# A change to a kernel

A Trainium2 kernel in raw Bass. Each change is traced through the code before it is run; then its result is given, and at the end why.

## The inputs

The reference program's inputs, by name, type and shape:

~~~text
x: float32 [8, 64, 256]
ctx_1024: float32 [8, 1024, 256]
mask_BxSxS2_ik1: int32 [8, 64, 1024]
L0_xattn_w_q: float32 [256, 256]
L0_xattn_w_k: float32 [256, 256]
L0_xattn_w_v: float32 [256, 256]
L0_xattn_w_o: float32 [256, 256]
L0_xattn_b_q: float32 [256]
L0_xattn_b_k: float32 [256]
L0_xattn_b_v: float32 [256]
L0_xattn_b_o: float32 [256]
L0_attn_log_dt: float32 [256, 1]
L0_attn_inv_w_real: float32 [256, 16]
L0_attn_w_imaginary: float32 [256, 16]
L0_attn_B: float32 [256, 16, 2]
L0_attn_P: float32 [1, 256, 16, 2]
L0_attn_C: float32 [256, 16, 2]
L0_attn_D: float32 [256]
L0_ffn_keys: float32 [16, 256]
L0_ffn_w1: float32 [16, 1024, 256]
L0_ffn_b1: float32 [16, 1024]
L0_ffn_w2: float32 [16, 256, 1024]
L0_ffn_b2: float32 [16, 256]
L0_ffn_rw: float32 [16, 256]
L0_ffn_rb: float32 [16]
L1_xattn_gamma: float32 [256]
L1_xattn_beta: float32 [256]
L1_attn_W_in: float32 [1024, 256]
L1_attn_W_out: float32 [256, 512]
L1_attn_W_sB: float32 [16, 512]
L1_attn_W_sC: float32 [16, 512]
L1_attn_W_sD1: float32 [128, 512]
L1_attn_W_sD2: float32 [512, 128]
L1_attn_conv_w: float32 [512, 1, 4]
L1_attn_conv_b: float32 [512]
L1_attn_A_param: float32 [512, 16]
L1_attn_D_param: float32 [512]
L1_ffn_gate_w: float32 [8, 256]
L1_ffn_wg: float32 [8, 128, 256]
L1_ffn_wu: float32 [8, 128, 256]
L1_ffn_wd: float32 [8, 256, 128]
L1_ffn_sg: float32 [128, 256]
L1_ffn_su: float32 [128, 256]
L1_ffn_sd: float32 [256, 128]
~~~

## The kernel

This version passes the check below. Parts that the changes do not touch are left out, as marked.

~~~python
from contextlib import ExitStack
import concourse.bass as bass
import numpy as np
from concourse import mybir
F32 = mybir.dt.float32
F32R = mybir.dt.float32r
I32 = mybir.dt.int32
ACT = mybir.ActivationFunctionType
ALU = mybir.AluOpType
AX = mybir.AxisListType
P = 128
B, S, D = 8, 64, 256
KEYS = 1024
TOK = B * S
TC = TOK // P
DC = D // P
KC = KEYS // P
HEADS, DH = 16, 16
HPC = HEADS // DC
PAIRS, PAIR_W = HPC // 2, 2 * DH
EPS = 1e-5
NSTATE, MODES = 16, 5
E0, TOP0, F0 = 16, 4, 1024
FC = F0 // P
E1, TOP1 = 9, 2
ROUTED1 = E1 - 1
DI, DISCR, KER = 512, 128, 4
CC = DI // P
NEG = -9000000000000000.0
EW = 2 * DC * F0
UNITS = FC
# ... lines 32 to 38 stand in the diff
GROUPS = NSTATE // GS
FB = 3
LAYERS = 6
Q_BANKS, FIRST_BANKS = (2, 3, 5, 6), (4, 7)
KEYS_AT, VALUES_AT, NEXT_KEYS_AT = (0, 2), (1, 3, 5, 7), (4, 6)
EARLY = 2
UNITS1 = CC * GROUPS
HELD_BANKS, Y_BANK, GATE_BANK, B_BANKS, C_BANK = (0, 2), 2, 3, (6, 3), 7
EARLY_IN = 1
X1_BANKS = (4, 5)
UP_BANKS, DOWN_BANKS, TURN_BANK = (0, 1, 7), (4, 5), 6
EARLY_BANKS, ROUTE_BANKS = (7, 6, 7, 7), (7, 6, 7, 6)
LOGIT_BANKS, SQUARE_BANK = (2, 4, 5, 0), 1
STACKS = D // 64
STAGE_AT, PHASE_AT, PLAN_END = 51 * 1024, 83 * 1024, 207 * 1024
def columns(widths):
    at, out = 0, {}
    for name, width in widths:
        out[name] = (at, at + width)
        at += width
    return out, at
FIRST, FIRST_W = columns([("wq", DC * 2 * D), ("bq", STACKS), ("wk", DC * D), ("bk", DC), ("wv", DC * D)])
TABLE, TABLE_W = columns([
    ("ident", P), ("quad", 4), ("pick", PAIR_W), ("before0", E0 * E0),
    ("before1", ROUTED1 * ROUTED1), ("ar", MODES), ("ai", MODES), ("cr", MODES), ("ci", MODES),
    ("alpha", B * MODES), ("beta", B * MODES), ("ones", P), ("minus_half", TC), ("minus_one", DC * MODES)])
LATER, LATER_W = columns([
    ("wo", DC * D), ("log_dt", DC), ("inv_w", DC * NSTATE), ("w_im", DC * NSTATE), ("B", DC * NSTATE * 2),
    ("P", DC * NSTATE * 2), ("C", DC * NSTATE * 2), ("D", DC), ("keys", DC * E0), ("rw", DC * E0),
    ("b1", E0 * FC), ("w_in", DC * 2 * DI), ("w_sbc", CC * 2 * NSTATE), ("w_sd1", CC * DISCR), ("w_sd2", DI),
    ("conv_w", CC * KER), ("conv_b", CC), ("a_param", CC * NSTATE), ("d_param", CC), ("w_out", CC * D),
    ("gate_w", DC * ROUTED1)])
ROWS, ROWS_W = columns([("bv", D), ("bo", D), ("gamma", D), ("beta", D), ("rb", E0)])
def part(tile, layout, name):
    a, b = layout[name]
    return tile[:, a:b]
class Order:
    def __init__(self, eng, sem):
        self.eng, self.sem, self.count = eng, sem, 0
    def mark(self, ins):
        self.count += 1
        ins.then_inc(self.sem, 1)
    def settle(self):
        self.eng.wait_ge(self.sem, self.count)
    def step(self, ins):
        self.mark(ins)
        self.settle()
def over(ap, n, axis):
    ap = ap.unsqueeze(axis)
    shape = list(ap.shape)
    shape[axis] = n
    return ap.broadcast_to(shape)
def build(nc, d, out):
    ctx = ExitStack()
    with ctx:
        names = set()
        def sem(name):
            assert name not in names
            names.add(name)
            return ctx.enter_context(nc.semaphore(name))
        base = -(-nc.sbuf_base // 64) * 64
        place = {"common": base, "stage": base + STAGE_AT, "phase": base + PHASE_AT}
# ... lines 101 to 162 left out
        y_tile = [sb("phase", f"y_tile{k}", [P, D]) for k in range(YB)]
# ... lines 164 to 182 left out
        hot_meta = sb("phase", "hot_meta", [P, HOT, 1 + E0])
        over_gate = sb("phase", "over_gate", [P, OVER])
        spare = sb("phase", "spare", [P, TILES])
        token_f = sb("phase", "token_f", [P, TILES])
        token = sb("phase", "token", [P, TILES], I32)
# ... lines 188 to 190 left out
        x_rows = sb("phase", "x_rows", [P, TILES - HOT, XW])
        hot = [sb("phase", f"hot{i}", [P, TC, P]) for i in range(HOT)]
# ... lines 193 to 201 left out
        zero = sb("common", "zero", [P, TILES * XW // Z_PARTS])
# ... lines 203 to 218 left out
        x_slots = nc.dram_tensor("x_slots", (TILES * P, XW), F32, kind="Internal").ap()
# ... lines 220 to 231 left out
        probsT2.append(sb("phase", "probsT21", [P, KC, P]))
        place["phase"] = top
        place["stage"] = base + STAGE_AT
        Bbc = sb("phase", "Bbc", [P, NSTATE, TOK])
        Cbc = sb("phase", "Cbc", [P, NSTATE, TOK])
        a_pad = sb("phase", "a_pad", [P, CC, B, S + KER - 1])
        aT = sb("phase", "aT", [P, CC, TOK])
        gT = sb("phase", "gT", [P, CC, TOK])
        delta = sb("phase", "delta", [P, CC, TOK])
        drive = sb("phase", "drive", [P, CC, TOK])
        conv_acc = sb("phase", "conv_acc", [P, CC, TOK])
        gated_sum = sb("phase", "gated_sum", [P, TOK])
        bc = sb("stage", "bc", [4 * NSTATE, TOK], F32R)
        two_hot = sb("stage", "two_hot", [4 * NSTATE, 2 * NSTATE], F32R)
        lowT = sb("stage", "lowT", [P, TOK])
        acc = lowT
        inject = [sb("stage", f"inject{k}", [P, GS, TOK]) for k in range(2)]
        shown = [sb("stage", f"shown{k}", [P, GS, TOK]) for k in range(2)]
        wf = [sb("phase", f"wf{k}", [P, 3 * D]) for k in range(FB)]
        place["phase"] = top
        f_hi = [sb("phase", f"f_hi{k}", [P, 3 * D], F32R) for k in range(FB)]
        f_lo = [sb("phase", f"f_lo{k}", [P, 3 * D], F32R) for k in range(FB)]
        x1_hi = sb("phase", "x1_hi", [P, DC, TOK], F32R)
        x1_lo = sb("phase", "x1_lo", [P, DC, TOK], F32R)
        act_f = [sb("phase", f"act_f{k}", [P, TOK]) for k in range(FB)]
        hid_f = [sb("phase", f"hid_f{k}", [P, TOK]) for k in range(FB)]
        hid_hi = [sb("phase", f"hid_hi{k}", [P, TOK], F32R) for k in range(FB)]
        hid_lo = [sb("phase", f"hid_lo{k}", [P, TOK], F32R) for k in range(FB)]
        logits1 = sb("phase", "logits1", [P, TC, ROUTED1])
        above1 = sb("phase", "above1", [P, TC, ROUTED1, ROUTED1])
        tied1 = sb("phase", "tied1", [P, TC, ROUTED1, ROUTED1])
        rank1 = sb("phase", "rank1", [P, TC, ROUTED1])
        best1 = sb("phase", "best1", [P, TC])
        gate1 = sb("phase", "gate1", [P, TC, E1])
        banks = ctx.enter_context(nc.psum_tensor("banks", [P, 8, 512], F32))
        def pb(i):
            return banks[:, i, :] if isinstance(i, int) else banks[:, bass.ds(i, 1), :].rearrange("p a n -> p (a n)")
        def two(i):
            return banks[:, 2 * i:2 * i + 2, :].rearrange("p a n -> p (a n)")
        loaded = {n: sem("loaded_" + n) for n in ("x", "first", "table", "later", "rows", "b2")}
        ctx_loaded = sem("ctx_loaded")
        raw_loaded = [sem(f"raw_loaded{k}") for k in range(WB)]
        stored = sem("stored")
        dve_step, pool_step = sem("dve_step"), sem("pool_step")
        stats_ready, moments_ready, var_ready, rstd_ready, xn_ready = (
            sem(n) for n in ("stats_ready", "moments_ready", "var_ready", "rstd_ready", "xn_ready"))
        pair_var_ready, pair_rstd_ready = sem("pair_var_ready"), sem("pair_rstd_ready")
        xt_done, xt0_ready, xt1_ready = sem("xt_done"), sem("xt0_ready"), sem("xt1_ready")
        q_done, q_hi_ready, q_lo_ready, heads_ready = sem("q_done"), sem("q_hi_ready"), sem("q_lo_ready"), sem("heads_ready")
        w_hi_ready, w_lo_ready, ctx_hi_ready, ctx_lo_ready = (
            sem(n) for n in ("w_hi_ready", "w_lo_ready", "ctx_hi_ready", "ctx_lo_ready"))
        proj_done, k_hi_ready, piece_taken = sem("proj_done"), sem("k_hi_ready"), sem("piece_taken")
        scores_done, raw_max, max_ready, exp_done = sem("scores_done"), sem("raw_max"), sem("max_ready"), sem("exp_done")
        t_done, pt0_ready, pt1_ready = sem("t_done"), sem("pt0_ready"), sem("pt1_ready")
        quarter_done, masked_ready, attn_ready = sem("quarter_done"), sem("masked_ready"), sem("attn_ready")
        inverted, diag_ready, spread_taken, tile_added = (
            sem(n) for n in ("inverted", "diag_ready", "spread_taken", "tile_added"))
        out_done, x_updated = sem("out_done"), sem("x_updated")
        s4_norm = sem("s4_norm")
        s4_exp, taps_ready = sem("s4_exp"), sem("taps_ready")
        conv_ready, silu_ready, back_done = sem("conv_ready"), sem("silu_ready"), sem("back_done")
        zeroed, sel_ready, counted, slots_ready, scattered = (
# ... lines 294 to 300 stand in the diff
        gate_turned, gateT_ready, bias_done = (sem(n) for n in ("gate_turned", "gateT_ready", "bias_done"))
        up_done, gelu_done, down_done = sem("up_done"), sem("gelu_done"), sem("down_done")
        mask_loaded = sem("mask_loaded")
        ctxT2_loaded, ctxN2_loaded, wf_loaded = raw_loaded[1:], rows_loaded + [zeroed], [loaded[n] for n in ("x", "first", "table")]
        maskneg_ready, scores2_done, max2_ready, exp2_done = (
            sem(n) for n in ("maskneg_ready", "scores2_done", "max2_ready", "exp2_done"))
        turned2, left2_ready, right2_ready, mixed_done = (sem(n) for n in ("turned2", "left2_ready", "right2_ready", "mixed_done"))
        mixed_taken = sem("mixed_taken")
        early_turned, early_ready = sem("early_turned"), sem("early_ready")
        expa_ready, pads_ready, ag_done, a_ready, g_ready = (sem(n) for n in ("expa_ready", "pads_ready", "ag_done", "a_ready", "g_ready"))
        conv1_ready, a_silu, bc_done, bc_ready = (sem(n) for n in ("conv1_ready", "a_silu", "bc_done", "bc_ready"))
        low_done, low_ready, step_done, abs_ready, soft_ready, drive_ready = (
            sem(n) for n in ("low_done", "low_ready", "step_done", "abs_ready", "soft_ready", "drive_ready"))
        soft_taken, relu_ready, cut_ready = (sem(n) for n in ("soft_taken", "relu_ready", "cut_ready"))
        Bbc_done, Cbc_done = (sem(n) for n in ("Bbc_done", "Cbc_done"))
        Bbc_ready = [sem(f"Bbc{s}_ready") for s in range(GS)]
        Cbc_ready = [sem(f"Cbc{s}_ready") for s in range(GS)]
        decay_ready, inject_ready, scanned, shown_ready, shown_used, y_ready, gated_ready = (
            sem(n) for n in ("decay_ready", "inject_ready", "scanned", "shown_ready", "shown_used", "y_ready", "gated_ready"))
        gates_done = sem("gates_done")
        bc_hi_ready, two_hot_ready, first_tap, exp_soft, projected = (
            sem(n) for n in ("bc_hi_ready", "two_hot_ready", "first_tap", "exp_soft", "projected"))
        out1_done = sem("out1_done")
        logits1_done, centred1, gate1_exp, gate1_ready = (sem(n) for n in ("logits1_done", "centred1", "gate1_exp", "gate1_ready"))
        f_hi_ready, f_lo_ready, x1_hi_ready, x1_lo_ready, gu_done, gu_free, silu1_ready, hid_ready = (
            sem(n) for n in ("f_hi_ready", "f_lo_ready", "x1_hi_ready", "x1_lo_ready", "gu_done", "gu_free", "silu1_ready", "hid_ready"))
        hid_hi_ready, hid_lo_ready, down1_done, combined1 = (
            sem(n) for n in ("hid_hi_ready", "hid_lo_ready", "down1_done", "combined1"))
        def starts(m):
            return delta[:, m, :].rearrange("p (b s) -> p b s", b=B)[:, :, 0:1]
        def raw_loads(k):
            return 16 * len(range(k, TILES, WB))
        def norm_of(k, t):
            return TC * (k - 1) + t + 1
        def piece_at(b, step, last=False):
            return 8 * b + (3 + step - sum(last and step > at for at in NEXT_KEYS_AT))
        block = ctx.enter_context(nc.Block())
        @block.sync
        def _(sp):
            sp.dma_start(X[:], d["x"].rearrange("(c p) n -> p c n", p=P)).then_inc(loaded["x"], 16)
            sp.dma_start(table[:], d["table"]).then_inc(loaded["table"], 16)
            sp.dma_start(first[:], d["first"]).then_inc(loaded["first"], 16)
            sp.dma_start(ctx_raw[:], d["ctxT"][0]).then_inc(ctx_loaded, 16)
            sp.dma_start(rows[:], d["rows"]).then_inc(loaded["rows"], 16)
            sp.dma_start(later[:], d["later"]).then_inc(loaded["later"], 16)
            sp.dma_start(b2[:], d["b2"]).then_inc(loaded["b2"], 16)
            with sp.Fori(0, B - 1) as n:
                sp.wait_ge(ctx_lo_ready, DC * n + DC)
                sp.dma_start(ctx_raw[:], d["ctxT"][bass.ds(n + 1, 1)].rearrange("a p c n -> p (a c) n")).then_inc(ctx_loaded, 16)
            def expert(i):
                if i < E0:
                    of = d["w0"][i]
                else:
                    if i == E0:
                        sp.wait_ge(slots_ready, 2)
                    e = sp.value_load(owner[0:1, i - E0:i - E0 + 1], min_val=0, max_val=E0 - 1)
                    of = d["w0"][bass.ds(e, 1)].rearrange("a p n -> p (a n)")
                sp.dma_start(raw[i % WB][:], of).then_inc(raw_loaded[i % WB], 16)
            def context_T(p):
                sp.dma_start(ctxT2[p][:], d["ctxT"][2 * p:2 * p + 2].rearrange("b p c n -> p b c n"))\
                    .then_inc(ctxT2_loaded[p], 16)
            def context_N(p):
# ... lines 363 to 380 left out
            sp.wait_ge(down_done, UNITS)
# ... lines 382 to 384 left out
            for k, (a, b) in enumerate(zip(X_PIECES, X_PIECES[1:])):
                if k == 1:
                    sp.dma_start(hot_meta[:], by_row[:, 0:HOT, D:XW]).then_inc(rows_loaded[1], 16)
                sp.dma_start(x_rows[:, a - HOT:b - HOT, :], by_row[:, a:b, :]).then_inc(rows_loaded[k], 16)
            for i in range(TILES):
                sp.wait_ge(down_done, UNITS * (i + 1))
                if i and i + WB < TILES:
                    expert(i + WB)
                if i >= TILES - WB and i < TILES - 1:
                    p, normal = divmod(i - (TILES - WB), 2)
                    (context_N if normal else context_T)(p)
            sp.wait_ge(y_added, 16 * TILES)
# ... lines 397 to 415 left out
        def _(pool):
# ... lines 417 to 558 left out
                        tt(s4l[k][:, :, c, :], over(Z[k][:, :, c], B, 1),
                           part(table, TABLE, name).rearrange("p (l m) -> p l m", l=B), mul)
                tt(s4l[0][:], s4l[0][:], s4l[1][:], add)
                for m in range(1, MODES):
                    tt(s4l[0][:, :, :, 0], s4l[0][:, :, :, 0], s4l[0][:, :, :, m], add)
                order.step(nc.gpsimd.tensor_copy(taps[:], s4l[0][:, :, :, 0]))
                nc.gpsimd.tensor_tensor(taps[:, 0, :], taps[:, 0, :], part(later, LATER, "D"), add).then_inc(taps_ready, 1)
            pool.wait_ge(loaded["table"], 16)
            for t in range(TC):
                rstd_of(1, t)
            for j, n in enumerate(("wk", "wv")):
                pool.wait_ge(w_hi_ready, j + 1)
                nc.gpsimd.tensor_tensor(w_kv[j][1][:], part(first, FIRST, n).rearrange("p (c n) -> p c n", c=DC),
                                        w_kv[j][0][:].bitcast(F32), ALU.subtract).then_inc(w_lo_ready, 1)
            context_low(0, 0)
            split_heads(0)
            taps_parts = filter_taps()
            next(taps_parts)
            context_low(1, 1)
            diagonals(0, 0)
            split_heads(1)
            next(taps_parts)
            for b in range(1, B - 1):
                diagonals(b - 1, 1)
                next(taps_parts)
                context_low(b + 1, (b + 1) % 2)
                diagonals(b, 0)
                split_heads(b + 1)
            diagonals(B - 2, 1)
            next(taps_parts)
            for _ in taps_parts:
                pass
            for t in range(TC - 1):
                rstd_of(2, t)
            diagonals(B - 1, 0)
            diagonals(B - 1, 1)
            rstd_of(2, TC - 1)
            pool.wait_ge(x_updated, 1)
            nc.gpsimd.memset(zero[:], 0.0).then_inc(pads_ready, 1)
            keys3 = part(later, LATER, "keys").rearrange("p (c e) -> p c e", c=DC)
            rw3 = part(later, LATER, "rw").rearrange("p (c e) -> p c e", c=DC)
            order.step(nc.gpsimd.tensor_tensor(key_sum[:], keys3, keys3, ALU.add))
            nc.gpsimd.tensor_tensor(key_sum[:], key_sum[:], rw3, ALU.add).then_inc(keys_ready, 1)
            order.step(nc.gpsimd.tensor_tensor(key_sq[:], keys3, keys3, ALU.mult))
            nc.gpsimd.tensor_scalar(key_sq[:], key_sq[:], -1.0, 0.0, ALU.mult, ALU.add).then_inc(keys_ready, 1)
            for t in range(TC):
                rstd_of(3, t)
            pool.wait_ge(zeroed, 32)
            pool.wait_ge(slots_ready, 1)
            pool.wait_ge(gate_ready, 1)
            for t in range(TC):
                for j in range(TOP0):
                    k = TOP0 * t + j
                    nc.gpsimd.indirect_dma_start(x_slots, bass.IndirectOffsetOnAxis(slots[:, k:k + 1], 0), x_ext[:, t, :], None)\
                        .then_inc(scattered, 16)
            def mask_term(p):
                pool.wait_ge(mask_loaded, 16 * TC)
                nc.gpsimd.tensor_scalar(mask[p][:].bitcast(F32), mask[p][:], 0, NEG * 16, ALU.is_equal, ALU.mult)\
                    .then_inc(maskneg_ready, 1)
            def rstd_of_pair(p):
                pool.wait_ge(pair_var_ready, p + 1)
# ... lines 620 to 626 stand in the diff
                                             compute_op=ALU.add).then_inc(y_added, 16)
            for i in range(TILES):
                add_rows(i)
                if i < TC:
                    mask_term(i)
            for t in range(TC):
                rstd_of(4, t)
            for p in range(TC):
                rstd_of_pair(p)
                rstd_of(5, p)
            pool.wait_ge(x_updated, 4)
            nc.gpsimd.memset(a_pad[:, :, :, 0:KER - 1], 0.0).then_inc(pads_ready, 1)
            def injected(m):
                for g in range(GROUPS):
                    n = GROUPS * m + g
                    if m == 0:
                        for ready in Bbc_ready:
                            pool.wait_ge(ready, g + 1)
                    if g == 0:
                        pool.wait_ge(drive_ready, m + 1)
                    if n >= 2:
                        pool.wait_ge(scanned, n - 1)
                    nc.gpsimd.tensor_tensor(inject[g % 2][:], Bbc[:, GS * g:GS * (g + 1), :],
                                            over(drive[:, m, :], GS, 1), ALU.mult).then_inc(inject_ready, 1)
                    if g == GROUPS // 2 and m + 1 < CC:
                        step_end(m + 1)
            def step_end(m):
                pool.wait_ge(soft_ready, CC)
                pool.wait_ge(relu_ready, CC)
                nc.gpsimd.tensor_tensor(delta[:, m, :], delta[:, m, :], drive[:, m, :], ALU.add).then_inc(soft_taken, 1)
                pool.wait_ge(soft_taken, m + 1)
                nc.gpsimd.tensor_tensor(drive[:, m, :], delta[:, m, :], aT[:, m, :], ALU.mult).then_inc(drive_ready, 1)
                pool.wait_ge(drive_ready, m + 1)
                nc.gpsimd.memset(starts(m), 0.0).then_inc(cut_ready, 1)
            pool.wait_ge(a_silu, CC)
            for m in range(CC):
                injected(m)
            def split_low1(n):
                for k in range(FB):
                    pool.wait_ge(f_hi_ready, FB * n + (k + 1))
                    nc.gpsimd.tensor_tensor(f_lo[k][:], wf[k][:], f_hi[k][:].bitcast(F32), ALU.subtract).then_inc(f_lo_ready, 1)
            for t in range(TC):
                rstd_of(6, t)
            split_low1(0)
            with pool.Fori(1, E1 // FB) as n:
                split_low1(n)
        @block.scalar
        def _(act):
            def transposed(k):
                act.wait_ge(xt_done, 2 * k - 1)
                nc.scalar.activation(xnT[:, 0, :], pb(0), ACT.Copy).then_inc(xt0_ready, 1)
            def token_high(k, in_banks, to, ready, low_ready):
                for c in range(DC):
                    act.wait_ge(xt_done, 2 * k - 5 + c)
                    nc.scalar.activation(to[:, c, :], pb(in_banks[c]), ACT.Copy).then_inc(ready, 1)
                act.wait_ge(low_ready, 1)
                nc.scalar.activation(xnT[:, 0, :], pb(in_banks[0]), ACT.Copy).then_inc(xt0_ready, 1)
            def context_high(b, k):
                act.wait_ge(ctx_loaded, 16 * b + 16)
                for c in range(DC):
                    nc.scalar.activation(ctx_hi[k][:, c, :], ctx_raw[:, c, :], ACT.Copy).then_inc(ctx_hi_ready, 1)
# ... lines 688 to 751 left out
            for i in range(TILES):
                if i < E0:
                    at = UNITS * i
                else:
                    if i == E0:
                        act.wait_ge(slots_ready, 2)
                    at = act.value_load(owner[0:1, i - E0:i - E0 + 1], min_val=0, max_val=E0 - 1) * UNITS
                for u in range(UNITS):
                    n = UNITS * i + u
# ... lines 761 to 895 left out
        def _(dve):
# ... lines 897 to 1036 left out
            order.mark(nc.vector.tensor_scalar(by_tile[:], inc[:, 0:E0], float(P), None, ALU.mult))
            order.mark(nc.vector.tensor_scalar(first_row[:], inc[:, 0:E0], float(P), -float(P), ALU.mult, ALU.add))
            order.mark(nc.vector.tensor_scalar(over_row[:], inc[:, 0:E0], -float(P), float(P * E0), ALU.mult, ALU.add))
            order.mark(nc.vector.memset(earlier[:, 0:1], 0.0))
# ... lines 1041 to 1044 left out
            order.mark(nc.vector.tensor_scalar(x_ext[:, :, D], x_ext[:, :, D], here[:], None, ALU.add))
            order.mark(nc.vector.memset(picked[:], 0.0))
            order.mark(nc.vector.memset(restart[:], 1.0))
            order.step(nc.vector.memset(afresh[:], 1.0))
            order.mark(nc.vector.memset(restart[:, :, 0:1], 0.0))
            order.mark(nc.vector.memset(afresh[:, :, 0:1], 0.0))
# ... lines 1051 to 1053 left out
            for c in range(DC):
                order.step(nc.vector.tensor_scalar(conv[0][:, c, :], xnT[:, c, :], taps[:, 0, c:c + 1], None, ALU.mult))
                for l in range(1, B):
                    later_cols = conv[0][:, c, l * S:TOK]
                    ins = nc.vector.scalar_tensor_tensor(later_cols, xnT[:, c, 0:TOK - l * S], taps[:, l, c:c + 1],
# ... lines 1059 to 1084 left out
            def router():
                dve.wait_ge(logits_done, 1)
                order.step(nc.vector.tensor_tensor(rb[:], pb(SQUARE_BANK)[:, 0:E0], part(rows, ROWS, "rb"), ALU.add))
                for t in range(TC):
# ... lines 1089 to 1092 left out
                    order.mark(nc.vector.max(largest[:, t, :], logits[:, t, :]))
                order.settle()
                least = over(largest[:, :, TOP0 - 1], E0, 2)
                order.mark(nc.vector.tensor_tensor(above[:], logits[:], least, ALU.is_gt))
                order.step(nc.vector.tensor_tensor(tied[:], logits[:], least, ALU.is_equal))
                order.mark(nc.vector.tensor_reduce(more[:], above[:], AX.X, ALU.add))
# ... lines 1099 to 1102 left out
                order.mark(nc.vector.tensor_tensor(sel[:], above[:], tied[:], ALU.add))
                dve.wait_ge(sel_ready, 1)
                nc.vector.tensor_tensor_scan(flat(passed[:]), flat(afresh[:]), flat(picked[:]), 0.0, ALU.mult, ALU.add)                    .then_inc(sel_ready, 1)
                order.settle()
            def centre():
                nc.vector.tensor_tensor(logits[:], logits[:], over(largest[:, :, 0], E0, 2), ALU.subtract).then_inc(centred, 1)
            def count_within():
                order.step(nc.vector.tensor_tensor_scan(flat(nth[:]), flat(restart[:]), flat(sel[:]), 0.0, ALU.mult, ALU.add))
                order.step(nc.vector.tensor_tensor(nth[:], nth[:], sel[:], ALU.mult))
                order.mark(nc.vector.tensor_tensor(chosen[:], over(nth[:], TOP0, 2),
                                                   over(over(inc[:, 0:TOP0], TC, 1), E0, 3), ALU.is_equal))
            def one_hot(i):
                nc.vector.tensor_tensor(hot[i][:], over(pos[:, :, i], P, 2), over(inc[:], TC, 1), ALU.is_equal).then_inc(sel_ready, 1)
            def place_rows():
                dve.wait_ge(counted, 1)
                found = pb(3)[:, 0:E0 * (TC + 1)].rearrange("p (e t) -> p t e", t=TC + 1)
                before, total = found[:, 0:TC, :], found[:, TC, :]
                order.step(nc.vector.scalar_tensor_tensor(pos[:], before, 1.0, sel[:], ALU.add, ALU.mult))
                one_hot(0)
                gates()
                order.mark(nc.vector.tensor_tensor(slot[:], before, over(first_row[:], TC, 1), ALU.add))
                order.step(nc.vector.tensor_tensor(past[:], over(total, TOP0 - 1, 2), over(by_tile[:, 0:TOP0 - 1], E0, 1), ALU.is_gt))
                order.step(nc.vector.tensor_reduce(extra[:], past[:], AX.X, ALU.add))
                order.step(nc.vector.tensor_tensor_scan(extra_sum[:], unit[:, 0:E0], extra[:], 0.0, ALU.mult, ALU.add))
                order.step(nc.vector.tensor_tensor(shift[:], extra_sum[:], extra[:], ALU.subtract))
                order.step(nc.vector.scalar_tensor_tensor(shift[:], shift[:], float(P), over_row[:], ALU.mult, ALU.add))
                order.step(nc.vector.scalar_tensor_tensor(shifted[:], before, float(P), over(shift[:], TC, 1), ALU.is_ge, ALU.mult))
                order.step(nc.vector.tensor_tensor(slot[:], slot[:], shifted[:], ALU.add))
                order.step(nc.vector.tensor_tensor(chosen[:], chosen[:], over(slot[:], TOP0, 2), ALU.mult))
                order.step(nc.vector.tensor_reduce(slot_f[:], chosen[:], AX.X, ALU.add))
                nc.vector.tensor_copy(slots[:], slot_f[:].rearrange("p t j -> p (t j)")).then_inc(slots_ready, 1)
            def owners():
                order.step(nc.vector.tensor_tensor(ended[:], over(extra_sum[:], OVER, 1), over(inc[:, 0:OVER], E0, 2), ALU.is_lt))
                order.step(nc.vector.tensor_reduce(owner_f[:], ended[:], AX.X, ALU.add))
                order.step(nc.vector.tensor_scalar(owner_f[:], owner_f[:], float(E0 - 1), None, ALU.min))
                nc.vector.tensor_copy(owner[:], owner_f[0:1, :]).then_inc(slots_ready, 1)
                order.step(nc.vector.tensor_scalar(over_gate[:], owner_f[:], 1.0, None, ALU.add))
                order.step(nc.vector.tensor_tensor(owner_hot[:], over(over_gate[:], E0, 2), over(inc[:, 0:E0], OVER, 1), ALU.is_equal))
            def gates():
                dve.wait_ge(gate_exp, 1)
                order.step(nc.vector.tensor_tensor(gate[:], gate[:], sel[:], ALU.mult))
                order.step(nc.vector.tensor_reduce(best[:], gate[:], AX.X, ALU.add))
                order.step(nc.vector.reciprocal(best[:], best[:]))
                nc.vector.tensor_tensor(x_ext[:, :, D + 1:XW], gate[:], over(best[:], E0, 2), ALU.mult).then_inc(gate_ready, 1)
            def tokens_of(tiles, found):
                order.step(nc.vector.tensor_scalar(spare[:, tiles], found, 0.0, here[:], ALU.is_equal, ALU.mult))
                order.step(nc.vector.scalar_tensor_tensor(token_f[:, tiles], found, float(TOK), spare[:, tiles], ALU.add, ALU.add))
                order.step(nc.vector.tensor_copy(token[:, tiles], token_f[:, tiles]))
            def rows_arrive(k):
                if k == 1:
                    dve.wait_ge(rows_loaded[1], 32)
                    tokens_of(slice(0, HOT), hot_meta[:, :, 0])
                else:
                    dve.wait_ge(rows_loaded[k], 16)
                a, b = X_PIECES[k], X_PIECES[k + 1]
                tokens_of(slice(a, b), x_rows[:, a - HOT:b - HOT, D])
                if k == 2:
                    order.step(nc.vector.tensor_tensor(owner_hot[:], owner_hot[:], x_rows[:, E0 - HOT:TILES - HOT, D + 1:XW], ALU.mult))
                    order.step(nc.vector.tensor_reduce(over_gate[:], owner_hot[:], AX.X, ALU.add))
            def gate_at(i):
                if i < HOT:
                    return hot_meta[:, i, 1 + i:2 + i]
                if i < E0:
                    return x_rows[:, i - HOT, D + 1 + i:D + 2 + i]
                return over_gate[:, i - E0:i - E0 + 1]
            def take_rows(i):
                dve.wait_ge(rows_turned, i + 1)
                if i >= 2:
                    dve.wait_ge(up_done, UNITS * (i - 1))
                nc.vector.tensor_copy(xT[i % 2][:].rearrange("p c n -> p (c n)"), pb(TURN_BANK)[:, 0:DC * P]).then_inc(xT_ready, 1)
            def take_tile(i):
                dve.wait_ge(down_done, UNITS * (i + 1))
                if i >= YB:
# ... lines 1176 to 1187 stand in the diff
            count_within()
            centre()
            order.settle()
            place_rows()
            take_rows(0)
            for i in range(1, HOT):
                one_hot(i)
            owners()
            for i in range(TILES):
                if i + 1 < TILES:
                    take_rows(i + 1)
                if i == HOT - 1:
                    for k in range(len(X_PIECES) - 1):
                        rows_arrive(k)
                    for j in range(HOT - 1):
                        weigh_tile(j)
                if i == 3:
                    dve.wait_ge(bias_done, 1)
                    order.step(nc.vector.tensor_tensor(
                        X[:], X[:], banks[:, 2:4, :].rearrange("p a (t n) -> p (a t) n", n=D), ALU.add))
                take_tile(i)
            def arrive(t):
                dve.wait_ge(gathered[t], 16)
                order.step(nc.vector.tensor_tensor(X[:, t, :], X[:, t, :], x_sum[:, t, :], ALU.add))
                norm_begin(4, t)
            def greatest(p):
                k = p % 2
                dve.wait_ge(scores2_done, p + 1)
                dve.wait_ge(maskneg_ready, p + 1)
                if p >= 2:
                    dve.wait_ge(turned2, 2 * (p - 1))
                order.step(nc.vector.tensor_tensor(probs2[k][:], two(k), mask[p][:].bitcast(F32), ALU.add))
                order.step(nc.vector.tensor_reduce(stat2[:, p, 0:1], probs2[k][:], AX.X, ALU.max))
                nc.vector.tensor_scalar(stat2[:, p, 0:1], stat2[:, p, 0:1], -1.0 / 16, None, ALU.mult).then_inc(max2_ready, 1)
            def normalise(p):
                dve.wait_ge(exp2_done, p + 1)
                order.step(nc.vector.tensor_scalar(stat2[:, p, 1:2], stat2[:, p, 1:2], stat2[:, p, 1:2], EPS, ALU.mult, ALU.mult))
                raw, scaled = pb(6 + p % 2)[:, 0:D], xn[:, p, :]
                dve.wait_ge(mixed_done, p + 1)
                order.step(nc.vector.bn_stats(stats[:, p, :], raw))
                order.step(nc.vector.bn_aggr(moments[:, p, :], stats[:, p, :]))
                nc.vector.tensor_tensor(stat2[:, p, 2:3], moments[:, p, 1:2], stat2[:, p, 1:2], ALU.add).then_inc(pair_var_ready, 1)
                nc.vector.scalar_tensor_tensor(scaled, raw, moments[:, p, 0:1], part(rows, ROWS, "gamma"),
                                               ALU.subtract, ALU.mult).then_inc(mixed_taken, 1)
                dve.wait_ge(mixed_taken, p + 1)
                dve.wait_ge(pair_rstd_ready, p + 1)
                order.mark(nc.vector.scalar_tensor_tensor(X[:, p, :], scaled, stat2[:, p, 3:4], X[:, p, :], ALU.mult, ALU.add))
            def leave(p):
                order.settle()
                if p == TC - 1:
                    dve.sem_inc(x_updated, 1)
                norm_begin(5, p)
                norm_tile(5, p)
            arrive(0)
            for t in range(TC):
                if t + 1 < TC:
                    arrive(t + 1)
                norm_tile(4, t)
            dve.wait_ge(xn_ready, norm_of(4, TC - 1))
            order.mark(nc.vector.tensor_tensor(X[:], X[:], over(part(rows, ROWS, "beta"), TC, 1), ALU.add))
            dve.sem_inc(x_updated, 1)
# ... lines 1249 to 1258 left out
            for m in range(CC):
# ... lines 1260 to 1262 left out
                for k in range(KER - 1):
                    ins = nc.vector.scalar_tensor_tensor(y, a_pad[:, m, :, k:k + S], conv_w[:, m, k:k + 1], y, ALU.mult, ALU.add)
# ... lines 1265 to 1400 left out
        def _(pe):
# ... lines 1402 to 1548 left out
                pe.wait_ge(sel_ready, i + 3)
                if i:
                    pe.wait_ge(xT_ready, i)
                for c in range(DC):
                    for t in range(TC):
                        last = mm(pb(TURN_BANK)[:, c * P:(c + 1) * P], x_ext[:, t, c * P:(c + 1) * P], hot[i][:, t, :], t == 0, t == TC - 1)
                last.then_inc(rows_turned, 1)
            def turn_rows(i):
                if i < HOT:
                    return dispatch(i)
                if i in X_PIECES:
                    pe.wait_ge(rows_loaded[X_PIECES.index(i)], 32 if i == X_PIECES[1] else 16)
                if i:
                    pe.wait_ge(xT_ready, i)
                for c in range(DC):
                    last = nc.tensor.transpose(pb(TURN_BANK)[:, c * P:(c + 1) * P], x_rows[:, i - HOT, c * P:(c + 1) * P], ident)
                last.then_inc(rows_turned, 1)
            def up(n):
                i, u = divmod(n, UNITS)
                if u == 0:
                    pe.wait_ge(raw_loaded[i % WB], 16 * (i // WB + 1))
                    pe.wait_ge(xT_ready, i + 1)
                if n >= 3:
                    pe.wait_ge(gelu_done, n - 2)
                for c in range(DC):
                    at = c * F0 + u * P
                    last = mm(pb(UP_BANKS[n % 3])[:, 0:P], raw[i % WB][:, at:at + P], xT[i % 2][:, c, :], c == 0, c == DC - 1)
                last.then_inc(up_done, 1)
            def down(n):
                i, u = divmod(n, UNITS)
                pe.wait_ge(gelu_done, n + 1)
                if u == 0 and i >= 2:
                    pe.wait_ge(y_taken, i - 1)
                at = EW // 2 + u * D
                mm(pb(DOWN_BANKS[i % 2])[:, 0:D], mid[n % HB][:], raw[i % WB][:, at:at + D], u == 0, u == UNITS - 1).then_inc(down_done, 1)
            def count_rows():
                pe.wait_ge(sel_ready, 1)
                mm(pb(3)[:, 0:E0 * (TC + 1)], earlier[:, 0:P], picked[:, :, 1:TC + 2], True, False)
                pe.wait_ge(sel_ready, 2)
                mm(pb(3)[:, 0:E0 * (TC + 1)], ones, passed[:, :, 0:TC + 1], False, True).then_inc(counted, 1)
            def square_keys():
                pe.wait_ge(x_updated, 2)
                pe.wait_ge(keys_ready, 2)
                for c in range(DC):
                    last = mm(pb(SQUARE_BANK)[:, 0:E0], ones, key_sq[:, c, :], c == 0, c == DC - 1)
                last.then_inc(logits_done, 1)
            def route(t):
                pe.wait_ge(early_ready, t + 1)
                for c in range(DC):
                    last = mm(pb(LOGIT_BANKS[t])[:, 0:E0], xnT[:, c, t * P:(t + 1) * P], key_sum[:, c, :], c == 0, c == DC - 1)
                last.then_inc(logits_done, 1)
            square_keys()
            turn_tokens(3, 0, ROUTE_BANKS)
            turn_tokens(3, 1, ROUTE_BANKS)
            for t in range(TC):
                route(t)
                if t + 2 < TC:
                    turn_tokens(3, t + 2, ROUTE_BANKS)
            count_rows()
            turn_rows(0)
            up(0)
# ... lines 1610 to 1616 stand in the diff
                down(n)
                if i == 2 and u == 5:
                    pe.wait_ge(gate_ready, 1)
                    for t in range(TC):
                        last = nc.tensor.transpose(pb(3)[0:E0, t * P:(t + 1) * P], x_ext[:, t, D + 1:XW], ident)
                    last.then_inc(gate_turned, 1)
                if i == 3 and u == 2:
                    pe.wait_ge(gateT_ready, 1)
                    pe.wait_ge(loaded["b2"], 16)
                    for t in range(TC):
                        last = mm(pb(2 + t // 2)[:, (t % 2) * D:(t % 2 + 1) * D], gateT[:, t, :], b2[:], True, True)
                    last.then_inc(bias_done, 1)
            def score2(p):
                k = p % 2
                pe.wait_ge(ctxT2_loaded[p], raw_loads(p + 1) + 16)
                if p >= 2:
                    pe.wait_ge(max2_ready, p - 1)
                pe.wait_ge(early_ready, TC + p + 1)
                for half in range(2):
                    for c in range(DC):
                        for b in range(2):
                            last = mm(pb(2 * k + half)[64 * b:64 * b + 64, :], xnT[:, c, p * P + S * b:p * P + S * (b + 1)],
                                      ctxT2[p][:, b, c, half * 512:(half + 1) * 512], c == 0, c == DC - 1)
                last.then_inc(scores2_done, 1)
            def turn2(p):
                pe.wait_ge(exp2_done, p + 1)
                for half in range(2):
                    if p:
                        pe.wait_ge(right2_ready if half else left2_ready, p)
                    for j in range(KC // 2):
                        kc = half * (KC // 2) + j
                        last = nc.tensor.transpose(pb(4 + half)[:, j * P:(j + 1) * P], probs2[p % 2][:, kc * P:(kc + 1) * P], ident)
                    last.then_inc(turned2, 1)
            def mix2(p):
                pe.wait_ge(ctxN2_loaded[p], 48 if p % 2 else 32)
                pe.wait_ge(left2_ready, p + 1)
                pe.wait_ge(right2_ready, p + 1)
                if p >= 2:
                    pe.wait_ge(mixed_taken, p - 1)
                for kc in range(KC):
                    for b in range(2):
                        last = mm(pb(6 + p % 2)[64 * b:64 * b + 64, 0:D], probsT2[p % 2][:, kc, S * b:S * (b + 1)], ctxN2[p][:, b, kc, :],
                                  kc == 0, kc == KC - 1)
                last.then_inc(mixed_done, 1)
            turn_tokens(4, 0, EARLY_BANKS)
            score2(0)
            turn_tokens(4, 1, EARLY_BANKS)
            score2(1)
            turn2(0)
            for p in range(TC):
                if p + 2 < TC:
                    turn_tokens(4, p + 2, EARLY_BANKS)
                    score2(p + 2)
                if p + 1 < TC:
                    turn2(p + 1)
                mix2(p)
            w_in = weights(later, LATER, "w_in", DC)
            def project_in(o, m, cols=slice(0, TOK)):
                for c in range(DC):
                    last = mm(o[:, cols], w_in[:, c, m * P:(m + 1) * P], xnT[:, c, cols], c == 0, c == DC - 1)
                return last
# ... lines 1678 to 1897 left out
~~~

## The check

Each version is built for the chip and then run in the instruction-level simulator with its race detector on. The run must end, and the outputs must be finite and agree with the reference within bounds. A version can fail by a data race, a semaphore race, a deadlock, NaN or inf, wrong values, a read of memory that it has not written, or a refusal by the build. The simulator fills memory that was never written with NaN and refuses most reads of bytes that still belong to an earlier tile. The race detector takes semaphore waits and drains, with what follows from them, as order. Queue order serves between TensorE's matmuls and transposes, except in the row-tile case below; on another engine it does not order a compute instruction's write after an earlier compute instruction's read, whatever the distance. It also counts as data races, when nothing orders them, two engines on one PSUM bank and 32-partition quadrant, reads included; two matmuls from different row tiles of one tiling mode into one bank and quadrant; and two Pool instructions in which different Q7 cores both read or both write the same 16 partitions, the cores being counted from each operand's start partition. A wait on an engine's compute instruction covers its earlier compute instructions. Most reads of SBUF or PSUM bytes last written under another tensor's name are refused, padding included.

## Change 1, to the kernel above

~~~diff
--- before.py
+++ after.py
@@ -32,7 +32,7 @@
 OVER = E0 - 1
 TILES = E0 + OVER
 WB, HB, YB = 5, 4, 4
-HOT = 3
+HOT = 4
 X_PIECES = (HOT, HOT + 4, E0, TILES)
 XW, Z_PARTS = D + 1 + E0, 13
 GS = 2
@@ -294,7 +294,7 @@
             sem(n) for n in ("zeroed", "sel_ready", "counted", "slots_ready", "scattered"))
         rows_turned, xT_ready, y_taken = (sem(n) for n in ("rows_turned", "xT_ready", "y_taken"))
         rows_loaded = [sem(f"rows_loaded{k}") for k in range(len(X_PIECES) - 1)]
-        y_added = sem("y_added")
+        y_added, y_weighed = sem("y_added"), sem("y_weighed")
         gathered = [sem(f"gathered{t}") for t in range(TC)]
         keys_ready, logits_done, ssq_ready = sem("keys_ready"), sem("logits_done"), sem("ssq_ready")
         centred, gate_exp, gate_ready = sem("centred"), sem("gate_exp"), sem("gate_ready")
@@ -620,7 +620,10 @@
                 nc.gpsimd.tensor_tensor(stat2[:, p, 3:4], stat2[:, p, 2:3], part(table, TABLE, "minus_half")[:, 0:1], ALU.pow)\
                     .then_inc(pair_rstd_ready, 1)
             def add_rows(i):
-                pool.wait_ge(y_taken, i + 1)
+                if i < HOT - 1:
+                    pool.wait_ge(y_weighed, i + 1)
+                else:
+                    pool.wait_ge(y_taken, i + 1)
                 if i:
                     pool.wait_ge(y_added, 16 * i)
                 nc.gpsimd.indirect_dma_start(x_added, bass.IndirectOffsetOnAxis(token[:, i:i + 1], 0), y_tile[i % YB][:], None,
@@ -1176,12 +1179,12 @@
                     dve.wait_ge(y_added, 16 * (i - YB + 1))
                 y, o = y_tile[i % YB][:], pb(DOWN_BANKS[i % 2])[:, 0:D]
                 if i < HOT - 1:
-                    order.mark(nc.vector.tensor_copy(y, o))
+                    nc.vector.tensor_copy(y, o).then_inc(y_taken, 1)
                 else:
                     nc.vector.tensor_scalar(y, o, gate_at(i), None, ALU.mult).then_inc(y_taken, 1)
             def weigh_tile(i):
-                order.settle()
-                nc.vector.tensor_scalar(y_tile[i][:], y_tile[i][:], gate_at(i), None, ALU.mult).then_inc(y_taken, 1)
+                dve.wait_ge(y_taken, i + 1)
+                nc.vector.tensor_scalar(y_tile[i][:], y_tile[i][:], gate_at(i), None, ALU.mult).then_inc(y_weighed, 1)
             dve.wait_ge(x_updated, 2)
             layer_norm(3)
             router()
@@ -1610,7 +1613,7 @@
             up(1)
             for n in range(TILES * UNITS):
                 i, u = divmod(n, UNITS)
-                if u == 0 and i + 1 < TILES:
+                if u == UNITS // 2 and i + 1 < TILES:
                     turn_rows(i + 1)
                 if n + 2 < TILES * UNITS:
                     up(n + 2)
~~~

### Trace

1. Hunks in the diff's order.
   - `HOT = 4`: X_PIECES becomes (4, 8, 16, 31); `hot` gets four tiles, `hot_meta` four rows, `x_rows` 27. `dispatch`, `one_hot`, `gate_at`, `rows_arrive` and the SP loads follow.
   - A new semaphore `y_weighed`.
   - `add_rows`: Pool waits `y_weighed` for i<3, otherwise `y_taken`.
   - `take_tile`/`weigh_tile`: the copy out of PSUM bumps `y_taken` instead of the step semaphore; weighing waits `y_taken` and bumps `y_weighed`.
   - The PE loop calls `turn_rows(i + 1)` at u==4 instead of u==0.

2. Indices under HOT=4. SP loads k=0: `x_rows[:, 0:4]` from `by_row[:, 4:8]`. For k=1 it loads `hot_meta` (rows 0..3), then `x_rows[:, 4:12]` from 8:16. For k=2 it loads `x_rows[:, 12:27]` from 16:31. All 27 rows are written.
   rows_loaded[1] receives 16+16=32, the others 16. PE waits in `turn_rows` are: i=4, 16; i=8, 32 (`i == X_PIECES[1]`); i=16, 16. Index 31 is never called.
   `x_rows[:, E0 - HOT:TILES - HOT, ...]` is 12:27, 15 wide, which equals OVER. `gate_at(3)` reads `hot_meta[:, 3, 4:5]`, inside the 17 columns. Later waits on the reused semaphores are 32 for p=0 and p=2, 48 for p=1: 16+16, 16+16 and 32+16. They still agree.

3. Does dispatch(3) get its one-hot? The scan contributes to `sel_ready` and leaves it at 2, as `count_rows` expects; `one_hot(0)` makes 3. After `take_rows(0)`, `for i in range(1, HOT)` gives 4, 5, 6. `pe.wait_ge(sel_ready, i + 3)` is 6 for i=3.
   The values: `pos` is (before+1)·sel for expert 3, and slots are `before + first_row`, with first_row = 128·3 there. Row p of the dispatched tile is thus the same token as slot row p of tile 3, provided `by_row` keeps that layout, as tiles 0..2 require too. `hot_meta` row 3 therefore supplies the matching gate and token.

4. `y_taken` against the down banks. DVE gives counts 1, 2, 3 from copies 0, 1, 2 and 4 from take_tile(3), then one per tile.
   PE: `if u == 0 and i >= 2: pe.wait_ge(y_taken, i - 1)`. Tile 2 into bank 4 waits 1, the copy that read tile 0. Tile 3 into bank 5 waits 2; tile 4 into bank 4 waits 3, copy 2; tile 30 waits 29, take_tile(28). Each wait is on the instruction that read that bank, so the PE write never meets the DVE read.

5. Can a y tile be read or replaced too soon? Tiles 0..3 occupy slots 0..3 with YB=4. weigh_tile(0..2) wait `y_taken` 1, 2, 3, so the read after write on DVE is covered by a semaphore; the Trainium skill warns that the pipeline drain alone would not suffice.
   Pool adds 0..2 wait `y_weighed` 1..3, never the raw copy. Add 3 waits `y_taken` 4, given by the gated `tensor_scalar`. take_tile(4) waits y_added 16, so add 0 has finished with slot 0. take_tile(30) waits 16·27, which covers add 26 in slot 2.

6. Does the removed `order.settle()` leave something open? The copies were its marks, and now `y_taken` stands for them. `rows_arrive` ends every write by `order.step`. The gate for weighing is `hot_meta`, reached after `dve.wait_ge(rows_loaded[1], 32)`. `token[:, i]` was settled before any weighing; a wait on `y_weighed` covers DVE's earlier instructions, so the indirect DMA sees finished indices. Both counts have one incrementing engine, so no wait can be met by a different increment.

7. The moved turn, first trips. up(0), up(1) use xT[0]. At n=4 (tile 0, u=4) PE runs dispatch(1): needs `sel_ready` 4 and `xT_ready` 1, the latter given by take_rows(0), which read bank 6. Tile 1's first up is issued at n=6 and waits `xT_ready` 2. DVE take_rows(1) needs only rows_turned 2. The turn precedes the dependent up by two iterations, so the PE queue does not wait on a later instruction of its own.

8. A middle trip, around i=3, where DVE holds everything. DVE: take_rows(4) waits rows_turned 5 and up_done 24. PE issues turn_rows(4) at n=28, after the bias matmuls at u==2; ups through tile 2 are already issued.
   Tile 3's downs at u=0 needed `y_taken` 2, given by copy 1. turn_rows(4) waits rows_loaded[0], which SP issues after down_done 8. Lines 382 to 384 are left out and are taken as independent of tile 3.
   DVE then waits rows_loaded[1] and [2], also independent of later tiles; it weighs 0..2, waits bias_done (already issued by PE), adds X and takes tile 3. PE may run on to tile 5, u=0, which needs `y_taken` 4. Could DVE in iteration 4 block? take_rows(5) needs turn_rows(5) at n=36; tile 4's u=0 needs `y_taken` 3, present. No cycle.
   The gate transposes at i=2, u=5 use bank 3 and the ACT side is partly left out.

9. Last trip: turn_rows(30) at n=236 waits `xT_ready` 30 from take_rows(29). up(240) is issued at n=238 and waits `xT_ready` 31. take_rows(30) waits up_done 232, all of tile 28, the previous reader of xT[0]. At i=30 no turn is made. Bank 6 is next written by the layer-4 turn, which depends on later DVE work.

10. Does down_done still protect what SP uses it for? down_done 8(i+1) formerly implied turn_rows(i+1) had been issued earlier on PE. At u=4 it still precedes down 8i+7, so the implication holds, including before `expert` refills a raw buffer and before the context loads at the end.

11. Space and legality. `x_rows` shrinks by 273·4=1092 bytes, `hot_meta` grows by 17·4=68, `hot` by 2048: net 1024 bytes per partition. The phase sum cannot be formed because raw, mid and routing allocations are left out; the same lines decide whether shifted tiles alias an early prefetch. The printed sems total about 153 of the 256 the Trainium skill gives, so one more fits that count. Engines are unchanged: DVE reads PSUM and writes SBUF, while Pool's indirect DMA reads SBUF.

12. Weighing. No fault follows from the printed lines. The riskiest new access is down's reuse of banks 4 and 5 while tiles 0..2 are unweighted; it is closed by `nc.vector.tensor_copy(y, o).then_inc(y_taken, 1)` against `pe.wait_ge(y_taken, i - 1)`. What remains is the unseen 1 KiB of layout. The forecast is that the version will pass.

Verdict before the run: it passes the check (chance of passing: 80 in 100).

### Result

The version passed the check. It also gave the right result on a Trainium2 chip.

## Why change 1 passed

A near version deadlocked:

~~~text
DeadlockException: Deadlock detected!
simulate(): machine quiescent with 40 timeline(s) still parked — deadlock:
  Core 0: PE waits for DVE, DVE waits for PE.
  The program has branches, so an instruction said to be still to come may never run.
  Core 0: PE is stuck at I-7117 (Matmult, kernel.py:1403): y_taken (Sem165) is 0 and must be >= 1. DVE I-4648 (TensorScalarPtr, kernel.py:1184) would add 1, but comes 22 instructions after I
~~~

From that version to this one:

~~~diff
--- before.py
+++ after.py
@@ -295,5 +295,5 @@
         rows_turned, xT_ready, y_taken = (sem(n) for n in ("rows_turned", "xT_ready", "y_taken"))
         rows_loaded = [sem(f"rows_loaded{k}") for k in range(len(X_PIECES) - 1)]
-        y_added = sem("y_added")
+        y_added, y_weighed = sem("y_added"), sem("y_weighed")
         gathered = [sem(f"gathered{t}") for t in range(TC)]
         keys_ready, logits_done, ssq_ready = sem("keys_ready"), sem("logits_done"), sem("ssq_ready")
@@ -621,5 +621,8 @@
                     .then_inc(pair_rstd_ready, 1)
             def add_rows(i):
-                pool.wait_ge(y_taken, i + 1)
+                if i < HOT - 1:
+                    pool.wait_ge(y_weighed, i + 1)
+                else:
+                    pool.wait_ge(y_taken, i + 1)
                 if i:
                     pool.wait_ge(y_added, 16 * i)
@@ -1177,10 +1180,10 @@
                 y, o = y_tile[i % YB][:], pb(DOWN_BANKS[i % 2])[:, 0:D]
                 if i < HOT - 1:
-                    order.mark(nc.vector.tensor_copy(y, o))
+                    nc.vector.tensor_copy(y, o).then_inc(y_taken, 1)
                 else:
                     nc.vector.tensor_scalar(y, o, gate_at(i), None, ALU.mult).then_inc(y_taken, 1)
             def weigh_tile(i):
-                order.settle()
-                nc.vector.tensor_scalar(y_tile[i][:], y_tile[i][:], gate_at(i), None, ALU.mult).then_inc(y_taken, 1)
+                dve.wait_ge(y_taken, i + 1)
+                nc.vector.tensor_scalar(y_tile[i][:], y_tile[i][:], gate_at(i), None, ALU.mult).then_inc(y_weighed, 1)
             dve.wait_ge(x_updated, 2)
             layer_norm(3)
~~~

The rule comes from the code. PE frees a down bank with `if u == 0 and i >= 2: pe.wait_ge(y_taken, i - 1)`, so tile 2's first down needs `y_taken` 1.

With HOT = 3, DVE weighed tiles 0 and 1 in iteration 2, before `take_tile(2)`, so counts 1 and 2 came in time. With HOT = 4 the weighing sits in iteration 3, after `take_tile(2)`, which waits for `down_done` 24. If only weighing raises `y_taken`, PE and DVE wait on each other.

The near version did that. Its message has PE at a Matmult with `y_taken` 0 needing 1, and DVE's TensorScalarPtr I-4648 still to come. Its diff puts the increment there in `weigh_tile`. That the Matmult is tile 2's first down follows from the value 1; the name of the DVE instruction holding it is cut off. By the code DVE stops before `take_tile(2)`, in `take_rows(3)`: it waits for `rows_turned` 4, from the dispatch of tile 3, which PE issues at n = 20 (tile 2, u = 4), after the blocked down at n = 16.

Here `nc.vector.tensor_copy(y, o).then_inc(y_taken, 1)` signals that the bank has been read, which is all PE needs. The gated rows have their own count: `pool.wait_ge(y_weighed, i + 1)` keeps Pool from adding an unweighted tile, and `dve.wait_ge(y_taken, i + 1)` orders the weighing after the copy.

The trace in hindsight. The forecast was right. Step 4 decided it: the copies give 1, 2, 3, so tile 2's wait for 1 is met by copy 0.

Step 8 is false at "PE may run on to tile 5, u=0". While DVE is still in iteration 3, PE stops at up(40), issued at n = 38, because it waits for `xT_ready` 6 from take_rows(5), which DVE issues after `take_tile(3)`. The absence of a cycle stands.

Steps 8 and 11 rested on left-out lines: the SP loads and the layout. The pass settles the 1024 added bytes and the 153 printed semaphores as well.

To carry over. When a change defers a batch of work to a later iteration, check whether a semaphore raised by that work also frees a PSUM bank that an earlier iteration needs; if so, signal the release from work that is not deferred, such as the instruction that reads the bank.
